# Two-layer modulated transformer with linear attention, head attention and expert routing

A Trainium2 kernel in raw Bass, and a series of changes to it. Each change is traced through the code, then its result is given.

The kernel runs two transformer layers over 4096 tokens as a series of blocks, and the printed diffs concern layer 1's attention block. There `token_pipeline` walks 32 tiles of 128 tokens (called tokens here): a stage of lag n handles token s-n at step s, with steps 0 to 7 unrolled, steps 8 to 31 in a `Fori` of six iterations of four, and the remaining steps unrolled behind it. Each engine runs its own stage list in order, and the `c_` semaphores count finished tokens between engines. Three PSUM banks are shared by unlike stages: `b_turn` (`ps[5]`) by the transposes, `b_o` (`ps[6]`) by `b_pv` and `b_lg`, and `b_v` (`ps[7]`) by `qkv` and `b_pr`. The Trainium skill's page "PSUM — Partial Sum Buffer" states that two engines must not use one bank and 32-partition quadrant at once, that ScalarE and VectorE queues are strict FIFO, and that matmuls start and complete in program order.

## The inputs

The reference program's inputs, by name, type and shape:

~~~text
L0_attn_x: float32 [8, 512, 256]
L0_attn_Wqkv: float32 [768, 256]
L0_attn_Wproj: float32 [256, 256]
L0_attn_bproj: float32 [256]
L0_ffn_centroids: float32 [8, 256]
L0_ffn_ln_g: float32 [8, 256]
L0_ffn_ln_b: float32 [8, 256]
L0_ffn_w1: float32 [8, 1024, 256]
L0_ffn_b1: float32 [8, 1024]
L0_ffn_w2: float32 [8, 256, 1024]
L0_ffn_b2: float32 [8, 256]
L0_c: float32 [8, 256]
L0_wmod: float32 [256, 1536]
L1_attn_Wq: float32 [256, 256]
L1_attn_Wk: float32 [256, 256]
L1_attn_Wv: float32 [256, 256]
L1_attn_Wfc: float32 [256, 256]
L1_ffn_Wg: float32 [256, 8]
L1_ffn_W1: float32 [8, 256, 512]
L1_ffn_W2: float32 [8, 512, 256]
L1_c: float32 [8, 256]
L1_wmod: float32 [256, 1536]
~~~

## The kernel

This version passes the check below. Parts that the changes do not touch are left out, as marked.

~~~python
from contextlib import ExitStack
import numpy as np
import concourse.bass as bass
from concourse import mybir
ALU = mybir.AluOpType
ACT = mybir.ActivationFunctionType
AX = mybir.AxisListType
F32 = mybir.dt.float32
I32 = mybir.dt.int32
U32 = mybir.dt.uint32
P = 128
B, S, D = 8, 512, 256
T = B * S
NT = T // P
TB = S // P
C = D // P
H, HD = 16, 16
E = 8
F0, F1 = 1024, 512
NTILE = NT + E - 1
CAP = T // E
LN_EPS = 1e-5
ATT_EPS = 1e-6
PROB_BITS = 30
SA, CA, GA, SB_, CB, GB = range(6)
def constants():
# ... lines 27 to 31 left out
    iota_e = np.tile(np.arange(E) - E, (P, 1))
    restart = np.tile((np.arange(E * NT) % NT != 0), (P, 1))
    tile_no = np.tile(np.arange(NTILE + 1), (P, 1))
# ... lines 35 to 38 left out
N_CONST = 4 * P + E + E * NT + NTILE + 1
def two_layer_kernel(nc, a, dbg=None):
    ctx = ExitStack()
    with ctx:
        def sbuf(name, cols, dt=F32):
            return ctx.enter_context(nc.sbuf_tensor(name, [P, cols], dt))
        def sem(name):
            return ctx.enter_context(nc.semaphore(name))
# ... lines 47 to 63 left out
        psall = ctx.enter_context(nc.psum_tensor("psall", [P, 8 * 512], F32))
# ... lines 65 to 84 left out
        mod_d = nc.dram_tensor("mod_rows", [B, 2 * 6 * D], F32).ap()
        slots_in = nc.dram_tensor("slots_in", [NTILE * P, D], F32).ap()
        slots_out = nc.dram_tensor("slots_out", [NTILE * P, D], F32).ap()
# ... lines 88 to 106 left out
        def settle(eng):
            eng.nop(nofuse=True)
        def bc_mid(ap, n):
            return ap.unsqueeze(1).broadcast_to([ap.shape[0], n, ap.shape[1]])
# ... lines 111 to 124 left out
            def _(eng):
                eng.dma_start(cT, a["cT"]).then_inc(s_c, 16)
                eng.dma_start(wmod, a["wmod"]).then_inc(s_c, 16)
                eng.dma_start(cst[:, :], a["consts"]).then_inc(s_cst, 16)
                eng.dma_start(x3, a["x"].rearrange("(t p) d -> p t d", p=P)).then_inc(s_x, 16)
                eng.wait_ge(s_z, 1)
                eng.dma_start(slots_in.rearrange("(j p) d -> p j d", p=P), bc_mid(zeros, NTILE)).then_inc(s_zero, 16)
                eng.dma_start(wlo[:, :], a["w1"]).then_inc(s_w1, 16)
                eng.wait_ge(s_mr, 1)
                eng.dma_start(mod_d, mr[0:B, :]).then_inc(s_md, 16)
                eng.wait_ge(s_md, 16)
                eng.wait_ge(s_zero, 16)
            @block.scalar
            def _(eng):
                eng.wait_ge(s_c, 32)
                eng.activation(sgm, cT, ACT.Exp, scale=-1.0).then_inc(s_e, 1)
            @block.vector
            def _(eng):
                ch = Chain(eng, "s_v0")
                eng.memset(zeros, 0.0).then_inc(s_z, 1)
                ch.put(eng.memset(eps_t[:, :], LN_EPS))
                ch.put(eng.memset(vs[:, :], 1.0))
                eng.wait_ge(s_e, 1)
                ch.do(eng.tensor_scalar(sgm, sgm, 1.0, None, ALU.add))
                ch.do(eng.reciprocal(sgm, sgm))
                eng.tensor_tensor(cT, cT, sgm, ALU.mult).then_inc(s_sc, 1)
                eng.wait_ge(s_mm, 1)
                for n in range(6):
                    ch.put(eng.tensor_copy(mr[0:B, n * 512:(n + 1) * 512], ps[n][0:B, :]))
                ch.put(eng.tensor_copy(modT[:, :], ps[6][:, 0:2 * 12 * B]))
                ch.sync()
                for part in (CA, CB):
                    ch.put(eng.tensor_scalar(mr3[0:B, :, part, :], mr3[0:B, :, part, :], 1.0, None, ALU.add))
                    ch.put(eng.tensor_scalar(modT4[:, :, 2 * part:2 * part + 2, :],
                                             modT4[:, :, 2 * part:2 * part + 2, :], 1.0, None, ALU.add))
                ga3, gs3 = (g[0:B, :].rearrange("p (l d) -> p l d", l=2) for g in (g_abs, g_sgn))
                for part in (GA, GB):
                    g = mr3[0:B, :, part, :]
                    ch.put(eng.tensor_scalar(gs3, g, 0.0, 2.0, ALU.is_ge, ALU.mult))
                    ch.do(eng.scalar_tensor_tensor(ga3, g, -1.0, g, ALU.mult, ALU.max))
                    ch.do(eng.tensor_scalar(ga3, ga3, 0.25, None, ALU.max))
                    ch.do(eng.scalar_tensor_tensor(g, gs3, -1.0, ga3, ALU.add, ALU.mult))
                eng.memset(small[:, 0:1], 0.0).then_inc(s_mr, 1)
            @block.tensor
            def _(eng):
                eng.wait_ge(s_sc, 1)
                c4 = cT.rearrange("p (l c b) -> p l c b", l=2, c=C)
                for l in range(2):
                    for n in range(3):
                        for c in range(C):
                            eng.matmul(ps[3 * l + n][0:B, :], c4[:, l, c, :], wmod[:, l, c, n * 512:(n + 1) * 512],
                                       start=c == 0, stop=c == C - 1)
                    for j in range(12):
                        for c in range(C):
                            last = eng.matmul(ps[6][:, (l * 12 + j) * B:(l * 12 + j + 1) * B],
                                              wmod[:, l, c, j * P:(j + 1) * P], c4[:, l, c, :],
                                              start=c == 0, stop=c == C - 1)
                last.then_inc(s_mm, 1)
# ... lines 183 to 219 left out
        def load_modbc(eng, parts):
            for n, (l, j) in enumerate(parts):
                eng.dma_start(modbc[:, :, n, :],
                              mod_rows4[:, l, j, :].unsqueeze(0).broadcast_to([P, B, D])).then_inc(s_modbc, 16)
        names = ("mv std n nT hT q kv eq ek phiq phik kvo kvm att oT pr xa mv2 std2 h hTT hT2 aff affc gp mv3 std3 n2")
        ev = {n: sem("a_" + n) for n in names.split()}
        with nc.Block() as block:
            @block.sync
            def _(eng):
                eng.dma_start(wqkv, a["wqkv0"]).then_inc(s_wa, 16)
                eng.dma_start(wproj, a["wproj0"]).then_inc(s_wa, 16)
                eng.dma_start(cent, a["cent"]).then_inc(s_wa, 16)
                eng.dma_start(bproj, a["bproj"].partition_broadcast(P)).then_inc(s_wa, 16)
                load_modbc(eng, [(0, GA), (0, CB), (0, SB_), (0, GB)])
                eng.wait_ge(s_wa, 64)
                eng.wait_ge(s_modbc, 64)
            @block.vector
            def _(eng):
# ... lines 238 to 242 left out
                with eng.Fori(0, B) as b:
# ... lines 244 to 249 left out
                    eng.wait_ge(ev["eq"], b + 1)
                    ch.do(eng.tensor_scalar(fq, fq, 1.0, None, ALU.min))
                    for c in range(C):
                        last = eng.scalar_tensor_tensor(fq3[:, c, :], ps[2 + c][:, :], 0.0, fq3[:, c, :], ALU.max, ALU.add)
                    last.then_inc(ev["phiq"], 1)
                    eng.wait_ge(ev["ek"], b * TB + TB)
                    ch.do(eng.tensor_scalar(fk, fk, 1.0, None, ALU.min))
                    for k in range(TB):
                        last = eng.scalar_tensor_tensor(fk3[:, k, :], ps[4 + k][:, 0:D], 0.0, fk3[:, k, :], ALU.max, ALU.add)
# ... lines 259 to 269 left out
                    for c in range(C):
                        last = eng.tensor_tensor(oT[:, c, :], ps[c][:, :], nb[:, c * S:(c + 1) * S], ALU.mult)
                    last.then_inc(ev["oT"], 1)
                    eng.wait_ge(ev["oT"], b + 1)
                    eng.wait_ge(ev["pr"], b + 1)
                    for q in range(2):
# ... lines 276 to 282 left out
                    ch.do(eng.tensor_tensor(xb, xb, nb3, ALU.add))
                    stats(eng, ch, xt).then_inc(ev["mv2"], 1)
                    eng.wait_ge(ev["std2"], b + 1)
                    ch.put(normalize(eng, ch, nbk, xt))
# ... lines 287 to 304 left out
            def _(eng):
                with eng.Fori(0, B) as b:
# ... lines 307 to 312 left out
                    for c in range(C):
                        last = eng.activation(hT[:, c, :], ps[c][:, :], ACT.Identity, scale=mT(CA, c), bias=mT(SA, c))
                    last.then_inc(ev["hT"], 1)
                    eng.wait_ge(ev["q"], b + 1)
                    for c in range(C):
                        last = eng.activation(fq3[:, c, :], ps[2 + c][:, :], ACT.Exp)
                    last.then_inc(ev["eq"], 1)
                    for k in range(TB):
                        eng.wait_ge(ev["kv"], b * TB + (k + 1))
                        eng.activation(vs4[:, k, :, 0:P], ps[4 + k][:, D:2 * D].rearrange("p (c n) -> p c n", c=C), ACT.Copy)
                        eng.activation(fk3[:, k, :], ps[4 + k][:, 0:D], ACT.Exp).then_inc(ev["ek"], 1)
                    eng.wait_ge(ev["mv2"], b + 1)
                    stddev(eng).then_inc(ev["std2"], 1)
                    eng.wait_ge(ev["mv3"], b + 1)
                    stddev(eng).then_inc(ev["std3"], 1)
                    eng.wait_ge(ev["hTT"], b + 1)
                    for c in range(C):
                        last = eng.activation(hT[:, c, :], ps[c][:, :], ACT.Copy)
                    last.then_inc(ev["hT2"], 1)
            @block.tensor
            def _(eng):
                eng.wait_ge(s_cst, 16)
                eng.wait_ge(s_wa, 64)
                with eng.Fori(0, B) as b:
# ... lines 337 to 340 left out
                    last.then_inc(ev["nT"], 1)
                    eng.wait_ge(ev["hT"], b + 1)
                    for j in range(C):
                        for c in range(C):
                            last = eng.matmul(ps[2 + j][:, :], wqkv[:, c, j * P:(j + 1) * P], hT[:, c, :], start=c == 0, stop=c == C - 1)
                    last.then_inc(ev["q"], 1)
                    for k in range(TB):
                        for c in range(C):
                            last = eng.matmul(ps[4 + k][:, :], hT[:, c, k * P:(k + 1) * P], wqkv[:, c, D:3 * D], start=c == 0, stop=c == C - 1)
                        last.then_inc(ev["kv"], 1)
                    eng.wait_ge(ev["phiq"], b + 1)
# ... lines 352 to 360 left out
                    last.then_inc(ev["att"], 1)
                    eng.wait_ge(ev["oT"], b + 1)
                    for k in range(TB):
                        for c in range(C):
                            last = eng.matmul(ps[6 + k // 2][:, (k % 2) * D:(k % 2 + 1) * D], oT[:, c, k * P:(k + 1) * P], wproj[:, c, :],
                                              start=c == 0, stop=c == C - 1)
                    last.then_inc(ev["pr"], 1)
# ... lines 368 to 373 left out
                    for k in range(TB):
                        for c in range(C):
                            last = eng.matmul(ps[2][:, k * E:(k + 1) * E], hT[:, c, k * P:(k + 1) * P], cent[:, c, :], start=c == 0, stop=c == C - 1)
                    last.then_inc(ev["aff"], 1)
        cv = Carve(whi)
# ... lines 379 to 398 left out
        def choose(eng, ch):
            ch.do(eng.tensor_reduce(mx, key3, AX.X, ALU.max))
            ch.do(eng.tensor_tensor(te(eqx), key3, bc_last(mx, E), ALU.is_ge))
            ch.do(eng.tensor_tensor(te(eqx), te(eqx), bc_mid(iota_e, NT), ALU.mult))
            ch.do(eng.tensor_reduce(amin, te(eqx), AX.X, ALU.min))
            return eng.tensor_tensor(te(onehot), bc_mid(iota_e, NT), bc_last(amin, E), ALU.is_equal)
        def place(eng, ch):
# ... lines 406 to 418 left out
            ch.do(eng.tensor_reduce(texp_f, te(cmp), AX.X, ALU.add))
            ch.put(eng.tensor_scalar(tile_expert[:, :], texp_f, float(E - 1), None, ALU.min))
            ch.sync()
        def scatter_rows(eng, first):
# ... lines 423 to 429 left out
            def _(eng):
                ch = Chain(eng, "s_vp")
                choose(eng, ch).then_inc(p_one, 1)
                eng.wait_ge(p_pre, 1)
                place(eng, ch)
                eng.memset(small[:, 0:1], 0.0).then_inc(p_plan, 1)
                eng.wait_ge(p_exp, 1)
                ch.do(eng.tensor_scalar(weight[:, :], weight[:, :], 1.0, None, ALU.add))
                ch.do(eng.reciprocal(weight[:, :], weight[:, :]))
            @block.scalar
            def _(eng):
                eng.wait_ge(p_one, 1)
                eng.activation(weight[:, :], mx, ACT.Exp, scale=-1.0).then_inc(p_exp, 1)
            @block.tensor
            def _(eng):
                eng.wait_ge(p_one, 1)
                prefix_pe(eng, onehot).then_inc(p_pre, 1)
            @block.gpsimd
            def _(eng):
                eng.wait_ge(p_plan, 1)
                scatter_rows(eng, 0)
        class Tile:
            def __init__(self, i, at):
                self.j, self.par, self.pairs = i * 2 + at, at % 2, i + at // 2
                self.static = isinstance(i, int)
            def after(self, n):
                return not self.static or self.j >= n
        def pipeline(eng, stages, head, count=NTILE):
            def step(i, at):
                for lag, stage in stages:
                    if not isinstance(i, int) or 0 <= at - lag < count:
                        stage(Tile(i, at - lag))
            for at in range(head):
                step(0, at)
            pairs = (count - head) // 2
            with eng.Fori(0, pairs) as i:
                for k in range(2):
                    step(i, head + k)
            for at in range(head + 2 * pairs, count + max(lag for lag, _ in stages)):
                step(0, at)
        def expert_stage(tag, cv, w_up, w_down, nf, prep_in, hidden_act, finish, waits):
# ... lines 471 to 485 left out
            with nc.Block() as block:
                @block.sync
                def _(eng):
                    waits(eng, "sync")
                    def load(t):
                        if t.after(2):
                            eng.wait_ge(e_["tin"], t.j - 1)
                        eng.dma_start(xin[t.par], in_d[bass.ds(t.j, 1)].rearrange("o p d -> p (o d)")).then_inc(s_in[t.par], 16)
                    pipeline(eng, [(0, load)], head)
                @block.gpsimd
                def _(eng):
                    def store(t):
                        eng.wait_ge(e_["out"], t.j + 1)
                        eng.dma_start(out_d[bass.ds(t.j, 1)].rearrange("o p d -> p (o d)"), fout[t.par]).then_inc(s_st[t.par], 16)
                    pipeline(eng, [(3, store)], head)
                    for par in range(2):
                        eng.wait_ge(s_st[par], 16 * ((NTILE + 1 - par) // 2))
                @block.tensor
                def _(eng):
                    waits(eng, "tensor")
                    def turn_in(t):
                        eng.wait_ge(s_in[t.par], (t.pairs + 1) * 16)
                        if t.after(1):
                            eng.wait_ge(e_["inT"], t.j)
                        for c in range(C):
                            last = eng.transpose(b_in[:, c * P:(c + 1) * P], xin[t.par][:, c * P:(c + 1) * P], ident)
                        last.then_inc(e_["tin"], 1)
                    def up(t):
                        e = expert_of(eng, t)
                        eng.wait_ge(e_["inT"], t.j + 1)
                        if t.after(1):
                            eng.wait_ge(e_["hid"], t.j)
                        for n in range(nbank):
# ... lines 519 to 523 left out
                    def turn(t):
                        eng.wait_ge(e_["hid"], t.j + 1)
                        if t.after(1):
                            eng.wait_ge(e_["act"], t.j)
                        for f in range(nf):
                            last = eng.transpose(b_tr[f // 4][:, (f % 4) * P:(f % 4 + 1) * P], hid[t.par][:, f * P:(f + 1) * P], ident)
                        last.then_inc(e_["tr"], 1)
                    def down(t):
                        e = expert_of(eng, t)
                        eng.wait_ge(e_["act"], t.j + 1)
                        if t.after(2):
                            eng.wait_ge(e_["out"], t.j - 1)
                        for f in range(nf):
# ... lines 537 to 542 left out
                def _(eng):
                    waits(eng, "scalar")
                    def act_in(t):
                        e = expert_of(eng, t)
                        eng.wait_ge(e_["tin"], t.j + 1)
                        if t.after(2):
                            eng.wait_ge(e_["up"], t.j - 1)
                        settle(eng)
                        prep_in(eng, e, inT[t.par], b_in).then_inc(e_["inT"], 1)
                    def act_hidden(t):
                        e = expert_of(eng, t)
                        eng.wait_ge(e_["tr"], t.j + 1)
                        if t.after(2):
                            eng.wait_ge(e_["dn"], t.j - 1)
                        settle(eng)
                        hidden_act(eng, e, hidT[t.par], b_tr).then_inc(e_["act"], 1)
                    pipeline(eng, [(0, act_in), (2, act_hidden)], head)
                @block.vector
                def _(eng):
                    waits(eng, "vector")
                    def copy_hidden(t):
                        eng.wait_ge(e_["up"], t.j + 1)
                        if t.after(2):
                            eng.wait_ge(e_["tr"], t.j - 1)
                        for n in range(nbank):
                            last = eng.tensor_copy(hid[t.par][:, n * 512:(n + 1) * 512], b_up[n][:, :])
                        last.then_inc(e_["hid"], 1)
                    def out_rows(t):
                        e = expert_of(eng, t)
                        eng.wait_ge(e_["dn"], t.j + 1)
                        if t.after(2):
                            eng.wait_ge(s_st[t.par], t.pairs * 16)
                        finish(eng, e, fout[t.par], b_dn[t.par]).then_inc(e_["out"], 1)
                    pipeline(eng, [(1, copy_hidden), (3, out_rows)], head)
# ... lines 577 to 581 left out
        def waits0(eng, who):
            if who == "sync":
# ... lines 584 to 587 left out
                eng.dma_start(b2bc, a["b2"].unsqueeze(0).broadcast_to([P, E, D])).then_inc(s_bias, 16)
            else:
                eng.wait_ge(s_bias, 64)
                if who == "tensor":
# ... lines 592 to 607 left out
        GR = P // 8
# ... lines 609 to 616 left out
        sc = cv(GR * 32)
        qkT = cv(4 * P)
        cw = Carve(wlo)
        cw(8192)
        qk16 = cw(4 * 8 * P).rearrange("p (n t) -> p n t", n=4 * 8)
        qg = cw(H * P).rearrange("p (t h) -> p t h", t=P)
        h1s, h1T, tmp1, tmp2 = cw(D), cw(D), cw(D), cw(D)
        vp = [cw(GR * (HD + 1)).rearrange("p (g n) -> p g n", g=GR) for _ in range(2)]
        fin = [vs[:, 0:D], vs[:, D:2 * D]]
        vrow, orow = vs[:, 2 * D:3 * D], vs[:, 3 * D:4 * D]
        oc = extra[:, 0:D].rearrange("p (g d) -> p g d", g=GR)
        ln1, ln2 = ((small[:, o:o + 6], small[:, o + 6:o + 8], small[:, o + 8:o + 9]) for o in (0, 16))
        mx1, rs1 = small[:, 32:48], small[:, 48:64]
        b_s = psall[:, 0:4 * 512].rearrange("p (g n) -> p g n", g=GR)
        b_qk, b_turn, b_o, b_v = ps[4], ps[5], ps[6], ps[7]
        b_pv = b_o[:, 0:GR * (HD + 1)].rearrange("p (g n) -> p g n", g=GR)
        b_lg = b_o[:, 480:480 + E]
        b_pr = b_v[:, D:2 * D]
        qk_d = [nc.dram_tensor(f"qk_turn{i}", [4 * P, P], F32).ap() for i in range(2)]
        v_d = [nc.dram_tensor(f"v_turn{i}", [P, D], F32).ap() for i in range(2)]
        o_d = [nc.dram_tensor(f"o_turn{i}", [P, D], F32).ap() for i in range(2)]
        class Token:
            def __init__(self, i, at):
                self.t, self.par, self.pairs, self.b = i * 4 + at, at % 2, i * 2 + at // 2, i + at // 4
                self.static = isinstance(i, int)
            def after(self, n):
                return not self.static or self.t >= n
            def wait(self, eng, s, ahead):
                if self.after(-ahead):
                    count = self.t + (ahead + 1)
                    eng.wait_ge(s, min(count, NT) if self.static else count)
        def token_pipeline(eng, stages):
            head = 8
            def step(i, at):
                for lag, stage in stages:
                    if not isinstance(i, int) or 0 <= at - lag < NT:
                        stage(Token(i, at - lag))
            for at in range(head):
                step(0, at)
            with eng.Fori(0, (NT - head) // 4) as i:
                for k in range(4):
                    step(i, head + k)
            for at in range(NT, NT + max(lag for lag, _ in stages)):
                step(0, at)
        names = "f mv1 rs1 n nT hT qkv qke qo ss comp msk sub ex et pv oc tO oT pr mv2 rs2 h h1r tH h1T lg key gi"
        c_ = {n: sem("c_" + n) for n in names.split()}
        s_gat = [sem(f"s_gat{i}") for i in range(2)]
        s_qst, s_qld, s_vld, s_ost, s_old = (sem(n) for n in ("s_qst", "s_qld", "s_vld", "s_ost", "s_old"))
        s_vone, s_ebz = sem("s_vone"), sem("s_ebz")
        with nc.Block() as block:
            @block.sync
            def _(eng):
                eng.dma_start(wqkv1, a["wqkv1"]).then_inc(s_wa, 16)
                eng.dma_start(wfc, a["wfc"]).then_inc(s_wa, 16)
                eng.dma_start(wg, a["wg"]).then_inc(s_wa, 16)
                eng.dma_start(mask, a["mask"]).then_inc(s_wa, 16)
                load_modbc(eng, [(0, GB), (1, GA), (1, CB), (1, SB_)])
                eng.dma_start(wlo[:, 0:8192], a["W1"]).then_inc(s_l1w, 16)
                def turn_qkv(t):
                    eng.wait_ge(c_["qke"], t.t + 1)
                    eng.dma_start(qk_d[t.par].rearrange("(c p) t -> p c t", p=P), qkT.rearrange("p (c t) -> p c t", c=4)).then_inc(s_qst, 16)
                    if t.after(2):
                        eng.wait_ge(s_vld, t.t * 16 - 16)
                    eng.dma_start(v_d[t.par], vrow).then_inc(s_qst, 16)
                    eng.wait_ge(s_qst, t.t * 32 + 32)
                    if t.after(1):
                        eng.wait_ge(c_["ss"], t.t)
                    eng.dma_start(qk16[0:HD], qk_d[t.par].rearrange("(n d) t -> d n t", d=HD)).then_inc(s_qld, 16)
                def load_v(t):
                    if t.after(2):
                        eng.wait_ge(c_["pv"], t.t - 1)
                    else:
                        eng.wait_ge(s_vone, 1)
                    eng.dma_start(vp[t.par][:, :, 0:HD], v_d[t.par].rearrange("(g t) (h d) -> (t h) g d", g=GR, d=HD)
                                  ).then_inc(s_vld, 16)
                def turn_o(t):
                    eng.wait_ge(c_["oc"], t.t + 1)
                    eng.dma_start(o_d[t.par].rearrange("(g t) (h d) -> (t h) g d", g=GR, d=HD), oc).then_inc(s_ost, 16)
                    eng.wait_ge(s_ost, t.t * 16 + 16)
                    if t.after(1):
                        eng.wait_ge(c_["tO"], t.t)
                    eng.dma_start(orow, o_d[t.par]).then_inc(s_old, 16)
                token_pipeline(eng, [(1, turn_qkv), (2, load_v), (4, turn_o)])
            @block.gpsimd
            def _(eng):
                eng.memset(vp[0][:, :, HD:HD + 1], 1.0)
                eng.memset(vp[1][:, :, HD:HD + 1], 1.0).then_inc(s_vone, 1)
                eng.memset(ebd[0], 0.0)
                eng.memset(ebd[1], 0.0).then_inc(s_ebz, 1)
                eng.wait_ge(s_wa, 128)
                def gather(t):
                    if t.after(2):
                        eng.wait_ge(c_["f"], t.t - 1)
                    eng.tensor_copy(idx[t.par][:, :], slot_i[:, bass.ds(t.t, 1)]).then_inc(c_["gi"], 1)
                    eng.wait_ge(c_["gi"], t.t + 1)
                    settle(eng)
                    eng.indirect_dma_start(fin[t.par], None, slots_out, bass.IndirectOffsetOnAxis(idx[t.par][:, :].bitcast(U32), 0),
                                           bounds_check=NTILE * P - 1, oob_is_err=False).then_inc(s_gat[t.par], 16)
                def mask_scores(t):
                    eng.wait_ge(c_["comp"], t.t + 1)
                    s3 = sc.rearrange("p (g n) -> p g n", n=32)
                    eng.tensor_tensor(s3, s3, bc_mid(mask, GR), ALU.add).then_inc(c_["msk"], 1)
                token_pipeline(eng, [(0, gather), (3, mask_scores)])
            @block.vector
            def _(eng):
                ch = {}
                eng.wait_ge(s_modbc, 128)
                s_d = {n: sem("cd_" + n) for n in "t1 x1 b1 t2 x2 b2 n2a n2b mx rc".split()}
                def then(t, name, ins):
                    ins.then_inc(s_d[name], 1)
# ... lines 727 to 742 left out
                def add_attention(t):
                    eng.wait_ge(c_["pr"], t.t + 1)
                    then(t, "t2", eng.tensor_tensor(tmp2, b_pr, mb(t, 1), ALU.mult))
                    then(t, "x2", eng.tensor_tensor(xt(t), xt(t), tmp2, ALU.add))
                    moments(t, ln2, "b2", "mv2")
                def norm1(t):
                    eng.wait_ge(c_["rs1"], t.t + 1)
                    if t.after(1):
                        eng.wait_ge(c_["nT"], t.t)
                    eng.tensor_scalar(n1, xt(t), ln1[1][:, 0:1], ln1[2], ALU.subtract, ALU.mult).then_inc(c_["n"], 1)
                def norm2(t):
                    eng.wait_ge(c_["rs2"], t.t + 1)
                    if t.after(1):
                        eng.wait_ge(c_["h1r"], t.t)
                        eng.wait_ge(c_["tH"], t.t)
# ... lines 758 to 760 left out
                def keep_logits(t):
                    eng.wait_ge(c_["lg"], t.t + 1)
                    settle(eng)
                    eng.tensor_copy(key3[:, bass.ds(t.t, 1), :].rearrange("p o e -> p (o e)"), b_lg).then_inc(c_["key"], 1)
                def sub_max(t):
                    s3 = sc.rearrange("p (g n) -> p g n", n=32)
# ... lines 767 to 769 left out
                def turn_exp(t):
                    eng.wait_ge(c_["ex"], t.t + 1)
                    if t.after(2):
                        eng.wait_ge(c_["pv"], t.t - 1)
                    else:
                        eng.wait_ge(s_ebz, 1)
                    for q in range(4):
# ... lines 777 to 779 left out
                def divide(t):
                    eng.wait_ge(c_["pv"], t.t + 1)
                    if t.after(1):
                        eng.wait_ge(s_ost, t.t * 16)
                    then(t, "rc", eng.reciprocal(rs1, b_pv[:, :, HD]))
                    eng.tensor_tensor(oc, b_pv[:, :, 0:HD], bc_last(rs1, HD), ALU.mult).then_inc(c_["oc"], 1)
                token_pipeline(eng, [(7, keep_logits), (1, add_experts), (6, add_attention), (1, norm1), (6, norm2),
                                     (3, sub_max), (3, turn_exp), (4, divide)])
            @block.scalar
            def _(eng):
                s_l = [sem("ca_l1"), sem("ca_l2")]
                def rstd_of(t, n, ln, mv_name, done):
                    eng.wait_ge(c_[mv_name], t.t + 1)
                    eng.activation(ln[2], ln[1][:, 1:2], ACT.Ln, bias=eps_t[:, :]).then_inc(s_l[n], 1)
                    eng.wait_ge(s_l[n], t.t + 1)
                    eng.activation(ln[2], ln[2], ACT.Exp, scale=-0.5).then_inc(c_[done], 1)
                def rstd1(t):
                    rstd_of(t, 0, ln1, "mv1", "rs1")
                def rstd2(t):
                    rstd_of(t, 1, ln2, "mv2", "rs2")
                def shift_h(t):
                    eng.wait_ge(c_["nT"], t.t + 1)
                    if t.after(1):
                        eng.wait_ge(c_["qkv"], t.t)
                    settle(eng)
                    for c in range(C):
                        last = eng.activation(hTk[:, c * P:(c + 1) * P], b_turn[:, c * P:(c + 1) * P], ACT.Identity,
                                              scale=modT4[:, 1, 2 * CA + c, bass.ds(t.b, 1)], bias=modT4[:, 1, 2 * SA + c, bass.ds(t.b, 1)])
                    last.then_inc(c_["hT"], 1)
                def copy_oT(t):
                    eng.wait_ge(c_["tO"], t.t + 1)
                    if t.after(1):
                        eng.wait_ge(c_["pr"], t.t)
                    eng.activation(oTk, b_turn[:, D:2 * D], ACT.Copy).then_inc(c_["oT"], 1)
                def compact(t):
                    eng.wait_ge(c_["ss"], t.t + 1)
                    if t.after(1):
                        eng.wait_ge(c_["et"], t.t)
                    for q in range(4):
                        rows_q = slice(32 * q, 32 * q + 32)
                        last = eng.activation(sc[rows_q, :].rearrange("p (g n) -> p g n", n=32), b_s[rows_q, :, 32 * q:32 * q + 32], ACT.Copy)
                    last.then_inc(c_["comp"], 1)
                def order_q(t):
                    eng.wait_ge(s_qld, t.t * 16 + 16)
                    if t.after(1):
                        eng.wait_ge(c_["ss"], t.t)
                    eng.activation(qg[0:HD], qk16[0:HD, 0:H, :].rearrange("p h t -> p t h"), ACT.Copy).then_inc(c_["qo"], 1)
                def keep_qkv(t):
                    eng.wait_ge(c_["qkv"], t.t + 1)
                    if t.after(1):
                        eng.wait_ge(s_qst, t.t * 32)
                    eng.activation(qkT, b_qk[:, :], ACT.Copy)
                    eng.activation(vrow, b_v[:, 0:D], ACT.Copy).then_inc(c_["qke"], 1)
                def keep_h(t):
                    eng.wait_ge(c_["h"], t.t + 1)
                    settle(eng)
                    eng.activation(rows3[:, bass.ds(t.t, 1), :].rearrange("p o d -> p (o d)"), h1s, ACT.Copy).then_inc(c_["h1r"], 1)
                    eng.wait_ge(c_["tH"], t.t + 1)
                    if t.after(1):
                        eng.wait_ge(c_["lg"], t.t)
                    eng.activation(h1T, b_turn[:, 0:D], ACT.Copy).then_inc(c_["h1T"], 1)
                def exps(t):
                    eng.wait_ge(c_["sub"], t.t + 1)
                    eng.activation(sc, sc, ACT.Exp, scale=HD ** -0.5).then_inc(c_["ex"], 1)
                token_pipeline(eng, [(3, compact), (5, copy_oT), (1, rstd1), (1, shift_h), (6, rstd2), (1, keep_qkv), (6, keep_h), (2, order_q), (3, exps)])
            @block.tensor
            def _(eng):
                eng.wait_ge(s_wa, 128)
                def scores(t):
                    eng.wait_ge(c_["qo"], t.t + 1)
                    if t.after(1):
                        eng.wait_ge(c_["comp"], t.t)
                    for g in range(GR):
                        q = qg[0:HD, 8 * g:8 * g + 8, :].rearrange("p t h -> p (t h)")
                        k = qk16[0:HD, H:2 * H, 8 * g:8 * g + 8].rearrange("p h t -> p t h")
                        last = eng.matmul(b_s[:, g, :], q, k, start=True, stop=True)
                    last.then_inc(c_["ss"], 1)
                def turn_n(t):
                    eng.wait_ge(c_["n"], t.t + 1)
                    t.wait(eng, c_["oT"], -4)
                    for c in range(C):
                        last = eng.transpose(b_turn[:, c * P:(c + 1) * P], n1[:, c * P:(c + 1) * P], ident)
                    last.then_inc(c_["nT"], 1)
                def turn_o(t):
                    eng.wait_ge(s_old, t.t * 16 + 16)
                    t.wait(eng, c_["h1T"], -2)
                    for c in range(C):
                        last = eng.transpose(b_turn[:, D + c * P:D + (c + 1) * P], orow[:, c * P:(c + 1) * P], ident)
                    last.then_inc(c_["tO"], 1)
                def qkv(t):
                    eng.wait_ge(c_["hT"], t.t + 1)
                    if t.after(1):
                        eng.wait_ge(c_["qke"], t.t)
                    t.wait(eng, c_["mv2"], -5)
                    for m in range(4):
                        for c in range(C):
                            eng.matmul(b_qk[:, m * P:(m + 1) * P], wqkv1[:, c, m * P:(m + 1) * P], hTk[:, c * P:(c + 1) * P], start=c == 0, stop=c == C - 1)
                    for c in range(C):
                        last = eng.matmul(b_v[:, 0:D], hTk[:, c * P:(c + 1) * P], wqkv1[:, c, 2 * D:3 * D], start=c == 0, stop=c == C - 1)
                    last.then_inc(c_["qkv"], 1)
                def turn_h(t):
                    eng.wait_ge(c_["h"], t.t + 1)
                    t.wait(eng, c_["hT"], 5)
                    for c in range(C):
                        last = eng.transpose(b_turn[:, c * P:(c + 1) * P], h1s[:, c * P:(c + 1) * P], ident)
                    last.then_inc(c_["tH"], 1)
                def weigh(t):
                    eng.wait_ge(c_["et"], t.t + 1)
                    eng.wait_ge(s_vld, t.t * 16 + 16)
                    if t.after(1):
                        eng.wait_ge(c_["oc"], t.t)
                    t.wait(eng, c_["key"], -3)
                    for g in range(GR):
                        last = eng.matmul(b_pv[:, g, :], ebd[t.par][:, g, :], vp[t.par][:, g, :], start=True, stop=True)
                    last.then_inc(c_["pv"], 1)
                def project(t):
                    eng.wait_ge(c_["oT"], t.t + 1)
                    t.wait(eng, c_["qke"], 4)
                    for c in range(C):
                        last = eng.matmul(b_pr, oTk[:, c * P:(c + 1) * P], wfc[:, c, :], start=c == 0, stop=c == C - 1)
                    last.then_inc(c_["pr"], 1)
                def logits(t):
                    eng.wait_ge(c_["h1T"], t.t + 1)
                    t.wait(eng, c_["oc"], 2)
                    for c in range(C):
                        last = eng.matmul(b_lg, h1T[:, c * P:(c + 1) * P], wg[:, c, :], start=c == 0, stop=c == C - 1)
                    last.then_inc(c_["lg"], 1)
                token_pipeline(eng, [(7, logits), (5, turn_o), (1, turn_n), (1, qkv), (4, weigh), (6, turn_h), (5, project), (2, scores)])
        q_sub, q_exp, q_part, q_cnt, q_gt, q_ng, q_eq, q_pe, q_one, q_pre, q_plan = (
            sem("q_" + n) for n in "sub exp part cnt gt ng eq pe one pre plan".split())
        thr_f, cand_f = thr.bitcast(F32), cand.bitcast(F32)
        with nc.Block() as block:
            @block.sync
            def _(eng):
                eng.dma_start(wlo[:, 8192:16384], a["W2"]).then_inc(s_l1w, 16)
            @block.vector
            def _(eng):
                ch = Chain(eng, "s_vq")
                ch.do(eng.tensor_reduce(mx, key3, AX.X, ALU.max))
                eng.tensor_tensor(key3, key3, bc_last(mx, E), ALU.subtract).then_inc(q_sub, 1)
                eng.wait_ge(q_exp, 1)
                ch.do(eng.tensor_reduce(mx, key3, AX.X, ALU.add))
                ch.do(eng.reciprocal(mx, mx))
                ch.do(eng.tensor_tensor(key3, key3, bc_last(mx, E), ALU.mult))
                ch.put(eng.memset(thr, 0))
                ch.put(eng.memset(bit, 1 << (PROB_BITS - 1)))
                ch.sync()
                with eng.Fori(0, PROB_BITS) as i:
                    ch.loop(i, 5)
                    ch.do(eng.tensor_tensor(cand, thr, bit, ALU.bitwise_or))
                    ch.do(eng.tensor_tensor(te(tmp), key3, bc_mid(cand_f, NT), ALU.is_ge))
                    eng.tensor_reduce(part, te(tmp).rearrange("p t e -> p e t"), AX.X, ALU.add).then_inc(q_part, 1)
                    eng.wait_ge(q_cnt, i + 1)
                    ch.do(eng.scalar_tensor_tensor(add_i, ps[0][:, 0:E], float(CAP), bit, ALU.is_ge, ALU.mult))
                    ch.put(eng.tensor_tensor(thr, thr, add_i, ALU.bitwise_or))
# ... lines 935 to 947 left out
                ch.do(eng.tensor_reduce(anyt, te(sel), AX.X, ALU.max))
                ch.do(eng.tensor_tensor(tmp, key[:, :], sel, ALU.mult))
                ch.do(eng.scalar_tensor_tensor(tmp, sel, -1.0, tmp, ALU.add, ALU.add))
                ch.do(eng.tensor_tensor(te(tmp), te(tmp), bc_last(anyt, E), ALU.mult))
                ch.do(eng.tensor_scalar(anyt, anyt, -1.0, 1.0, ALU.mult, ALU.add))
                ch.do(eng.tensor_tensor(key3, key3, bc_last(anyt, E), ALU.mult))
                ch.do(eng.tensor_tensor(key[:, :], key[:, :], tmp, ALU.add))
                choose(eng, ch).then_inc(q_one, 1)
                ch.put(eng.tensor_copy(weight[:, :], mx))
# ... lines 957 to 960 left out
            def _(eng):
                eng.wait_ge(q_sub, 1)
                eng.activation(key[:, :], key[:, :], ACT.Exp).then_inc(q_exp, 1)
            @block.tensor
            def _(eng):
                with eng.Fori(0, PROB_BITS) as i:
                    eng.wait_ge(q_part, i + 1)
                    eng.matmul(ps[0][:, 0:E], ones, part, start=True, stop=True).then_inc(q_cnt, 1)
                eng.wait_ge(q_gt, 1)
                eng.matmul(ps[2][:, 0:E], ones, part, start=True, stop=True)
                eng.wait_ge(q_eq, 1)
                prefix_pe(eng, sel).then_inc(q_pe, 1)
                eng.wait_ge(q_one, 1)
                prefix_pe(eng, onehot).then_inc(q_pre, 1)
            @block.gpsimd
            def _(eng):
                eng.wait_ge(q_plan, 1)
                scatter_rows(eng, NT)
# ... lines 979 to 996 left out
            def _(eng):
                eng.dma_start(gb1, mod_rows4[:, 1, GB, :].unsqueeze(0).broadcast_to([P, B, D])).then_inc(z_gb, 16)
                out_b = a["out"].rearrange("(b k p) d -> b p k d", k=TB, p=P)
                with eng.Fori(0, B) as b:
                    eng.wait_ge(z_f, b * TB + (TB + 1))
                    eng.dma_start(out_b[bass.ds(b, 1)].rearrange("o p k d -> p (o k) d"), x3[:, bass.ds(b * TB, TB), :]).then_inc(z_out, 16)
                eng.wait_ge(z_out, 16 * B)
            @block.gpsimd
            def _(eng):
                with eng.Fori(0, B) as b:
                    for k in range(TB):
                        eng.wait_ge(z_f, b * TB + 1)
                        eng.tensor_copy(idx[k % 2][:, :], slot_i[:, bass.ds(b * TB + k, 1)]).then_inc(z_gi, 1)
                        eng.wait_ge(z_gi, b * TB + (k + 1))
                        settle(eng)
                        eng.indirect_dma_start(fr[k], None, slots_out, bass.IndirectOffsetOnAxis(idx[k % 2][:, :].bitcast(U32), 0),
                                               bounds_check=NTILE * P - 1, oob_is_err=False).then_inc(z_gat[k], 16)
                        if k >= 1:
                            eng.wait_ge(z_gat[k - 1], b * 16 + 16)
            @block.vector
            def _(eng):
                ch = Chain(eng, "s_vz")
                eng.memset(small[:, 0:1], 0.0).then_inc(z_f, 1)
                eng.wait_ge(z_gb, 16)
                with eng.Fori(0, B) as b:
                    ch.loop(b, TB)
                    for k in range(TB):
                        xk = x3[:, bass.ds(b * TB + k, 1), :].rearrange("p o d -> p (o d)")
                        eng.wait_ge(z_gat[k], b * 16 + 16)
                        ch.do(eng.scalar_tensor_tensor(fr[k], fr[k], weight[:, bass.ds(b * TB + k, 1)],
                                                       gb1[:, bass.ds(b, 1), :].rearrange("p o d -> p (o d)"), ALU.mult, ALU.mult))
                        eng.tensor_tensor(xk, xk, fr[k], ALU.add).then_inc(z_f, 1)
                    ch.end(B)
def kernel(L0_attn_x, L0_attn_Wqkv, L0_attn_Wproj, L0_attn_bproj, L0_ffn_centroids, L0_ffn_ln_g, L0_ffn_ln_b,
# ... lines 1031 to 1038 left out
    def turned(w):
        return np.swapaxes(np.asarray(w), -1, -2)
# ... lines 1041 to 1064 left out
    for name, arr in arrays.items():
        arr = np.ascontiguousarray(arr)
        feed["in_" + name] = arr
        aps[name] = nc.dram_tensor("in_" + name, arr.shape, mybir.dt.from_np(arr.dtype), kind="ExternalInput").ap()
    aps["out"] = nc.dram_tensor("out", [T, D], F32, kind="ExternalOutput").ap()
# ... lines 1070 to 1073 left out
~~~

## The check

Each version is built for the chip and then run in the instruction-level simulator with its race detector on. The run must end, and the outputs must be finite and agree with the reference within bounds. A version can fail by a data race (a PSUM bank conflict among them), a semaphore race, a deadlock, NaN or inf, wrong values, a read of memory that it has not written, or a refusal by the build. The simulator fills memory that was never written with NaN and refuses most reads of bytes that still belong to an earlier tile.

## Change 1, to the kernel above

~~~diff
--- before.py
+++ after.py
@@ -841,7 +841,7 @@
                 def exps(t):
                     eng.wait_ge(c_["sub"], t.t + 1)
                     eng.activation(sc, sc, ACT.Exp, scale=HD ** -0.5).then_inc(c_["ex"], 1)
-                token_pipeline(eng, [(3, compact), (5, copy_oT), (1, rstd1), (1, shift_h), (6, rstd2), (1, keep_qkv), (6, keep_h), (2, order_q), (3, exps)])
+                token_pipeline(eng, [(3, compact), (1, rstd1), (6, rstd2), (5, copy_oT), (1, shift_h), (2, order_q), (1, keep_qkv), (6, keep_h), (3, exps)])
             @block.tensor
             def _(eng):
                 eng.wait_ge(s_wa, 128)
@@ -856,7 +856,10 @@
                     last.then_inc(c_["ss"], 1)
                 def turn_n(t):
                     eng.wait_ge(c_["n"], t.t + 1)
-                    t.wait(eng, c_["oT"], -4)
+                    if t.after(1):
+                        eng.wait_ge(c_["hT"], t.t)
+                    if t.after(6):
+                        eng.wait_ge(c_["h1T"], t.t - 5)
                     for c in range(C):
                         last = eng.transpose(b_turn[:, c * P:(c + 1) * P], n1[:, c * P:(c + 1) * P], ident)
                     last.then_inc(c_["nT"], 1)
~~~

The change reorders the stages of the scalar engine's `token_pipeline` and replaces `turn_n`'s wait on `c_["oT"]` with waits on `c_["hT"]` and `c_["h1T"]`. Two things are to be checked: whether `copy_oT` has finished reading the `b_turn` bank before `turn_n` writes to it, and whether the new scalar stage order leaves no cycle of waits with the tensor, vector and sync engines.

At step 5 the tensor list issues `turn_o` for token 0, which fills the upper half of `b_turn`, and then `turn_n` for token 4, which writes the lower half of that bank. `copy_oT` for token 0 starts when `c_["tO"]` is 1 and reads `b_turn[:, D:2*D]` on 128 partitions.

For token 4 `turn_n` waits for `c_["n"]` at 5 and `c_["hT"]` at 4; `t.after(6)` is false. The 4 is reached by `shift_h` in step 4. The 5 comes from `norm1`, which waits for `rstd1` of token 4, and the new list has `rstd1` in front of `copy_oT`. Both counts can be reached before `copy_oT` has run, so the transposes may write during its read.

As to a circle, at step s `rstd2` needs token s-6's `project`, issued in step s-1 behind that token's `copy_oT`. `order_q` needs token s-2's load, which follows `keep_qkv` of step s-1. Both look one step back and no circle closes. The unordered use of bank 5 is a data race.

Verdict: it fails with a data race.

Result: the version failed with a data race.

~~~text
PsumBankConflict: PSUM bank conflict (core 0): Activation READ(psall) and the earlier PE WRITE(psall) both use PSUM bank 5, partitions 0-31, and nothing orders them: the earlier instruction is PE instruction #1484 and engine Activation is only synchronized with PE instructions through #1482. Two engines may not access one 2048-byte PSUM bank within the same 32-partition quadrant at the same time, reads included and whether or not their bytes overlap (here partitions 0-127 on PE and 0-127 on Activation): the bank is one single-ported RAM per partition and the hardware does not arbitrate. On trn2 the NEFF runs to completion and NRT reports TRAINIUM_NC_ERROR_TYPE_PSUM_COLLISION (NRT_EXEC_COMPLETED_WITH_ERR, code 1004), a colliding read can return corrupted data and a colliding Activation or DVE write is mostly dropped; measured for every pairing of a PE write, an Activation read or write and a DVE read or write in one block, clean across quadrants and across banks. Order the two with a semaphore wait, or put them on different banks. (neuron-cc's scheduler fences such pairs, in a pass concourse does not run; Tile serializes the accesses to each PSUM bank.)
[cut]
~~~

## Change 2, to the kernel above

~~~diff
--- before.py
+++ after.py
@@ -682,13 +682,12 @@
                     if t.after(1):
                         eng.wait_ge(c_["ss"], t.t)
                     eng.dma_start(qk16[0:HD], qk_d[t.par].rearrange("(n d) t -> d n t", d=HD)).then_inc(s_qld, 16)
-                def load_v(t):
                     if t.after(2):
                         eng.wait_ge(c_["pv"], t.t - 1)
                     else:
                         eng.wait_ge(s_vone, 1)
                     eng.dma_start(vp[t.par][:, :, 0:HD], v_d[t.par].rearrange("(g t) (h d) -> (t h) g d", g=GR, d=HD)
-                                  ).then_inc(s_vld, 16)
+                                  ).then_inc(s_qld, 16)
                 def turn_o(t):
                     eng.wait_ge(c_["oc"], t.t + 1)
                     eng.dma_start(o_d[t.par].rearrange("(g t) (h d) -> (t h) g d", g=GR, d=HD), oc).then_inc(s_ost, 16)
@@ -696,7 +695,7 @@
                     if t.after(1):
                         eng.wait_ge(c_["tO"], t.t)
                     eng.dma_start(orow, o_d[t.par]).then_inc(s_old, 16)
-                token_pipeline(eng, [(1, turn_qkv), (2, load_v), (4, turn_o)])
+                token_pipeline(eng, [(1, turn_qkv), (3, turn_o)])
             @block.gpsimd
             def _(eng):
                 eng.memset(vp[0][:, :, HD:HD + 1], 1.0)
~~~

The change folds `load_v` into `turn_qkv`, lets its DMA increment `s_qld` instead of `s_vld`, and moves `turn_o` on the sync engine from lag 4 to lag 3. Two things are to be checked: whether the `s_qld` count that `order_q` waits for means that its token's `qk16` has landed, and whether the `s_vld` counts awaited in `turn_qkv` and `weigh` are reached.

For token 0 `turn_qkv` issues the `qk16[0:HD]` load and, after `s_vone`, the `vp[t.par]` load. Both now carry `.then_inc(s_qld, 16)`, and no wait for the first load's completion stands between them. `order_q` for token 0 waits for `t.t * 16 + 16` = 16, while the two loads bring 32. The Trainium skill's page "DMA: Bandwidth & Descriptors" states that each engine a DMA uses adds its own 1 to the semaphore after its data has landed, independently of the other engines, so two DMAs in flight on one semaphore can fill the count between them. A 16 made of both loads' increments passes the wait while part of `qk16` is missing.

`turn_qkv` for token 2 waits for `s_vld` at 2 * 16 - 16 = 16, and `weigh` for token 0 waits for 16. The diff takes away the `.then_inc(s_vld, 16)` that met them, so both would stall. They stand in steps 3 and 4, while `order_q` of token 0 stands in step 2. The semaphore race on `s_qld` is met first.

Verdict: it fails with a semaphore race.

Result: the version failed with a semaphore race.

~~~text
SemaphoreRace: Activation (I-4422) waits for semaphore $197 s_qld >= 16, which can be met by SP (I-3228) (incremented it to 16) and also by SP (I-3230) (incremented it to 32): on hardware the wait may pass after either.
~~~

## Change 3, to the kernel above

~~~diff
--- before.py
+++ after.py
@@ -641,10 +641,6 @@
                 self.static = isinstance(i, int)
             def after(self, n):
                 return not self.static or self.t >= n
-            def wait(self, eng, s, ahead):
-                if self.after(-ahead):
-                    count = self.t + (ahead + 1)
-                    eng.wait_ge(s, min(count, NT) if self.static else count)
         def token_pipeline(eng, stages):
             head = 8
             def step(i, at):
@@ -841,7 +837,7 @@
                 def exps(t):
                     eng.wait_ge(c_["sub"], t.t + 1)
                     eng.activation(sc, sc, ACT.Exp, scale=HD ** -0.5).then_inc(c_["ex"], 1)
-                token_pipeline(eng, [(3, compact), (5, copy_oT), (1, rstd1), (1, shift_h), (6, rstd2), (1, keep_qkv), (6, keep_h), (2, order_q), (3, exps)])
+                token_pipeline(eng, [(3, compact), (1, rstd1), (6, rstd2), (5, copy_oT), (1, shift_h), (2, order_q), (1, keep_qkv), (6, keep_h), (3, exps)])
             @block.tensor
             def _(eng):
                 eng.wait_ge(s_wa, 128)
@@ -856,13 +852,17 @@
                     last.then_inc(c_["ss"], 1)
                 def turn_n(t):
                     eng.wait_ge(c_["n"], t.t + 1)
-                    t.wait(eng, c_["oT"], -4)
+                    if t.after(1):
+                        eng.wait_ge(c_["hT"], t.t)
+                    if t.after(6):
+                        eng.wait_ge(c_["h1T"], t.t - 5)
                     for c in range(C):
                         last = eng.transpose(b_turn[:, c * P:(c + 1) * P], n1[:, c * P:(c + 1) * P], ident)
                     last.then_inc(c_["nT"], 1)
                 def turn_o(t):
                     eng.wait_ge(s_old, t.t * 16 + 16)
-                    t.wait(eng, c_["h1T"], -2)
+                    if t.after(1):
+                        eng.wait_ge(c_["oT"], t.t)
                     for c in range(C):
                         last = eng.transpose(b_turn[:, D + c * P:D + (c + 1) * P], orow[:, c * P:(c + 1) * P], ident)
                     last.then_inc(c_["tO"], 1)
@@ -870,7 +870,6 @@
                     eng.wait_ge(c_["hT"], t.t + 1)
                     if t.after(1):
                         eng.wait_ge(c_["qke"], t.t)
-                    t.wait(eng, c_["mv2"], -5)
                     for m in range(4):
                         for c in range(C):
                             eng.matmul(b_qk[:, m * P:(m + 1) * P], wqkv1[:, c, m * P:(m + 1) * P], hTk[:, c * P:(c + 1) * P], start=c == 0, stop=c == C - 1)
@@ -879,7 +878,6 @@
                     last.then_inc(c_["qkv"], 1)
                 def turn_h(t):
                     eng.wait_ge(c_["h"], t.t + 1)
-                    t.wait(eng, c_["hT"], 5)
                     for c in range(C):
                         last = eng.transpose(b_turn[:, c * P:(c + 1) * P], h1s[:, c * P:(c + 1) * P], ident)
                     last.then_inc(c_["tH"], 1)
@@ -888,23 +886,24 @@
                     eng.wait_ge(s_vld, t.t * 16 + 16)
                     if t.after(1):
                         eng.wait_ge(c_["oc"], t.t)
-                    t.wait(eng, c_["key"], -3)
                     for g in range(GR):
                         last = eng.matmul(b_pv[:, g, :], ebd[t.par][:, g, :], vp[t.par][:, g, :], start=True, stop=True)
                     last.then_inc(c_["pv"], 1)
                 def project(t):
                     eng.wait_ge(c_["oT"], t.t + 1)
-                    t.wait(eng, c_["qke"], 4)
+                    if t.after(1):
+                        eng.wait_ge(c_["mv2"], t.t)
                     for c in range(C):
                         last = eng.matmul(b_pr, oTk[:, c * P:(c + 1) * P], wfc[:, c, :], start=c == 0, stop=c == C - 1)
                     last.then_inc(c_["pr"], 1)
                 def logits(t):
                     eng.wait_ge(c_["h1T"], t.t + 1)
-                    t.wait(eng, c_["oc"], 2)
+                    if t.after(1):
+                        eng.wait_ge(c_["key"], t.t)
                     for c in range(C):
                         last = eng.matmul(b_lg, h1T[:, c * P:(c + 1) * P], wg[:, c, :], start=c == 0, stop=c == C - 1)
                     last.then_inc(c_["lg"], 1)
-                token_pipeline(eng, [(7, logits), (5, turn_o), (1, turn_n), (1, qkv), (4, weigh), (6, turn_h), (5, project), (2, scores)])
+                token_pipeline(eng, [(1, turn_n), (5, turn_o), (1, qkv), (6, turn_h), (4, weigh), (5, project), (6, logits), (2, scores)])
         q_sub, q_exp, q_part, q_cnt, q_gt, q_ng, q_eq, q_pe, q_one, q_pre, q_plan = (
             sem("q_" + n) for n in "sub exp part cnt gt ng eq pe one pre plan".split())
         thr_f, cand_f = thr.bitcast(F32), cand.bitcast(F32)
~~~

The change removes `Token.wait`, drops or replaces the tensor engine's waits that used it, and reorders the scalar and tensor stages, with `logits` at lag 6. Two things are to be checked: whether `weigh` and `logits` write bank `b_o` only while neither `divide` nor `keep_logits` reads it, and whether `turn_n` writes bank `b_turn` only after `copy_oT` has read it.

At step s the new tensor list runs `weigh` for token s-4, `project` for s-5 and `logits` for s-6. `weigh` follows `turn_n`, whose `c_["n"]` comes from `norm1` behind `keep_logits`. `logits` waits for `c_["h1T"]` and `c_["key"]`, neither of which covers `divide` of token s-4 reading `b_pv` in the same bank. That pair is unordered from step 6, the first `logits`.

In step s-1 `copy_oT` of token s-6 stands before `shift_h` of token s-2, and `turn_n` of token s-1 waits for `c_["hT"]` at s-1. The `b_turn` read is over before that write.

Bank 7 breaks already in step 5. `qkv` of token 4 writes `b_v[:, 0:D]`, which `keep_qkv` of token 4 then reads into `vrow`. `weigh` of token 1 waits for counts of earlier steps. `project` of token 0 then writes `b_pr`, the bank's other half, after `c_["oT"]` at 1 alone. `copy_oT` stands before `keep_qkv` in the scalar list, so the write can meet the read: a data race.

Verdict: it fails with a data race.

Result: the version failed with a data race.

~~~text
PsumBankConflict: PSUM bank conflict (core 0): PE WRITE(psall) and the earlier Activation READ(psall) both use PSUM bank 7, partitions 0-31, and nothing orders them: the earlier instruction is Activation instruction #577 and engine PE is only synchronized with Activation instructions through #574. Two engines may not access one 2048-byte PSUM bank within the same 32-partition quadrant at the same time, reads included and whether or not their bytes overlap (here partitions 0-127 on Activation and 0-127 on PE): the bank is one single-ported RAM per partition and the hardware does not arbitrate. On trn2 the NEFF runs to completion and NRT reports TRAINIUM_NC_ERROR_TYPE_PSUM_COLLISION (NRT_EXEC_COMPLETED_WITH_ERR, code 1004), a colliding read can return corrupted data and a colliding Activation or DVE write is mostly dropped; measured for every pairing of a PE write, an Activation read or write and a DVE read or write in one block, clean across quadrants and across banks. Order the two with a semaphore wait, or put them on different banks. (neuron-cc's scheduler fences such pairs, in a pass concourse does not run; Tile serializes the accesses to each PSUM bank.)
[cut]
~~~

## Change 4, to the kernel above

~~~diff
--- before.py
+++ after.py
@@ -862,7 +862,8 @@
                     last.then_inc(c_["nT"], 1)
                 def turn_o(t):
                     eng.wait_ge(s_old, t.t * 16 + 16)
-                    t.wait(eng, c_["h1T"], -2)
+                    if t.after(1):
+                        eng.wait_ge(c_["oT"], t.t)
                     for c in range(C):
                         last = eng.transpose(b_turn[:, D + c * P:D + (c + 1) * P], orow[:, c * P:(c + 1) * P], ident)
                     last.then_inc(c_["tO"], 1)
@@ -870,7 +871,6 @@
                     eng.wait_ge(c_["hT"], t.t + 1)
                     if t.after(1):
                         eng.wait_ge(c_["qke"], t.t)
-                    t.wait(eng, c_["mv2"], -5)
                     for m in range(4):
                         for c in range(C):
                             eng.matmul(b_qk[:, m * P:(m + 1) * P], wqkv1[:, c, m * P:(m + 1) * P], hTk[:, c * P:(c + 1) * P], start=c == 0, stop=c == C - 1)
@@ -879,7 +879,6 @@
                     last.then_inc(c_["qkv"], 1)
                 def turn_h(t):
                     eng.wait_ge(c_["h"], t.t + 1)
-                    t.wait(eng, c_["hT"], 5)
                     for c in range(C):
                         last = eng.transpose(b_turn[:, c * P:(c + 1) * P], h1s[:, c * P:(c + 1) * P], ident)
                     last.then_inc(c_["tH"], 1)
~~~

The change makes `turn_o` wait on `c_["oT"]` instead of `c_["h1T"]`, and removes `qkv`'s wait on `c_["mv2"]` and `turn_h`'s on `c_["hT"]`. Two things are to be checked: whether `add_attention` has finished reading `b_pr` before `qkv` writes the same bank through `b_v`, and whether `keep_h` and `shift_h` have finished reading `b_turn` before `turn_o` and `turn_h` write there.

At step s `add_attention` reads `b_pr` for token s-6 and `qkv` writes `b_v[:, 0:D]` for token s-1, both in `ps[7]`. The vector list has `add_attention` before `norm1` of token s-1, and VectorE's queue is strict FIFO, so `c_["n"]` reaches s after that read. `turn_n` waits for this s and stands before `qkv`. The first pair is tokens 0 and 5 in step 6, the last tokens 26 and 31 in step 32.

In step s-1 `keep_h` of token s-7 reads `b_turn`. Step s of the tensor list opens with `logits` of token s-7, which waits for `c_["h1T"]` at s-6, the end of that read; `turn_o` and `turn_h` come later in the list.

`shift_h` of token s-1 is awaited by `qkv` with `c_["hT"]` at s, and `turn_h` stands behind `qkv`. `turn_o` has the `qkv` of step s-1 before it, which waited for `shift_h` of token s-2. Matmuls start and complete in program order, so these waits cover the later writes.

Verdict: it passes the check.

Result: the version passed the check.

## Change 5, to the kernel above

~~~diff
--- before.py
+++ after.py
@@ -879,7 +879,6 @@
                     last.then_inc(c_["qkv"], 1)
                 def turn_h(t):
                     eng.wait_ge(c_["h"], t.t + 1)
-                    t.wait(eng, c_["hT"], 5)
                     for c in range(C):
                         last = eng.transpose(b_turn[:, c * P:(c + 1) * P], h1s[:, c * P:(c + 1) * P], ident)
                     last.then_inc(c_["tH"], 1)
~~~

The change removes the wait on `c_["hT"]` from `turn_h`, which leaves its wait on `c_["h"]` as the only one in that stage. Two things are to be checked: whether `shift_h` has finished reading `b_turn[:, 0:D]` before `turn_h` overwrites it, and whether that order also holds in the steps that `token_pipeline` unrolls before and after its `Fori`.

At step s the tensor list issues `turn_n` and `qkv` for token s-1, `weigh` for token s-4 and then `turn_h` for token s-6. `shift_h` of token s-1 reads `b_turn[:, c * P:(c + 1) * P]` and ends with `last.then_inc(c_["hT"], 1)`. `qkv` holds `eng.wait_ge(c_["hT"], t.t + 1)`, which is s for token s-1. The removed line asked for token s-6 plus 6, also s. The tensor engine has therefore passed that count before it comes to `turn_h`, and its matmuls start and complete in program order, so the transposes follow the read.

In the unrolled head the first `turn_h` is token 0 in step 6, behind `qkv` of token 5 with its wait for 6. Step 7 pairs token 1 with token 6 and the count 7. Behind the `Fori`, step 32 pairs `turn_h` of token 26 with `qkv` of token 31 and the count 32. Steps 33 to 37 run `turn_h` for tokens 27 to 31; `shift_h` had its last token, 31, in step 32, and `qkv` has already waited for all 32.

Verdict: it passes the check.

Result: the version passed the check.

## Change 6, on top of change 5

~~~diff
--- before.py
+++ after.py
@@ -870,7 +870,6 @@
                     eng.wait_ge(c_["hT"], t.t + 1)
                     if t.after(1):
                         eng.wait_ge(c_["qke"], t.t)
-                    t.wait(eng, c_["mv2"], -5)
                     for m in range(4):
                         for c in range(C):
                             eng.matmul(b_qk[:, m * P:(m + 1) * P], wqkv1[:, c, m * P:(m + 1) * P], hTk[:, c * P:(c + 1) * P], start=c == 0, stop=c == C - 1)
~~~

The change removes the wait on `c_["mv2"]` from `qkv`, which keeps its waits on `c_["hT"]` and `c_["qke"]`. Two things are to be checked: whether `add_attention` has finished reading `b_pr` before `qkv` writes `b_v[:, 0:D]` in the same bank, and whether that order holds both in the unrolled head of `token_pipeline` and across the iterations of its `Fori`.

`project` of token s-6 writes `b_pr` in step s-1, and `add_attention` reads it in step s with `eng.tensor_tensor(tmp2, b_pr, mb(t, 1), ALU.mult)`. In step s `qkv` of token s-1 writes `b_v[:, 0:D]` in the same bank. The vector list runs `(6, add_attention), (1, norm1)`, so the read stands before `norm1` of token s-1 on a strict FIFO queue. That `norm1` brings `c_["n"]` to s, `turn_n` waits for s, and `qkv` stands behind `turn_n` and waits for `c_["hT"]` at s as well. The write therefore follows the read.

In the head `project` begins in step 5, so the first pairs are `add_attention` of token 0 with `qkv` of token 5 in step 6, and tokens 1 and 6 in step 7. In the `Fori` step 8 + 4i + k pairs token 2 + 4i + k with token 7 + 4i + k. Both lists run k from 0 to 3 in order, and k = 0 follows k = 3 of the iteration before, so the lag of five tokens is the same in all six iterations. The last `qkv`, token 31 in step 32, follows `add_attention` of token 26.

Verdict: it passes the check.

Result: the version passed the check.

## Change 7, on top of change 4

~~~diff
--- before.py
+++ after.py
@@ -856,7 +856,10 @@
                     last.then_inc(c_["ss"], 1)
                 def turn_n(t):
                     eng.wait_ge(c_["n"], t.t + 1)
-                    t.wait(eng, c_["oT"], -4)
+                    if t.after(1):
+                        eng.wait_ge(c_["hT"], t.t)
+                    if t.after(6):
+                        eng.wait_ge(c_["h1T"], t.t - 5)
                     for c in range(C):
                         last = eng.transpose(b_turn[:, c * P:(c + 1) * P], n1[:, c * P:(c + 1) * P], ident)
                     last.then_inc(c_["nT"], 1)
@@ -871,6 +874,7 @@
                     eng.wait_ge(c_["hT"], t.t + 1)
                     if t.after(1):
                         eng.wait_ge(c_["qke"], t.t)
+                    t.wait(eng, c_["mv2"], -5)
                     for m in range(4):
                         for c in range(C):
                             eng.matmul(b_qk[:, m * P:(m + 1) * P], wqkv1[:, c, m * P:(m + 1) * P], hTk[:, c * P:(c + 1) * P], start=c == 0, stop=c == C - 1)
@@ -879,6 +883,7 @@
                     last.then_inc(c_["qkv"], 1)
                 def turn_h(t):
                     eng.wait_ge(c_["h"], t.t + 1)
+                    t.wait(eng, c_["hT"], 5)
                     for c in range(C):
                         last = eng.transpose(b_turn[:, c * P:(c + 1) * P], h1s[:, c * P:(c + 1) * P], ident)
                     last.then_inc(c_["tH"], 1)
~~~

The change replaces `turn_n`'s wait on `c_["oT"]` with waits on `c_["hT"]` and `c_["h1T"]`, and restores `qkv`'s wait on `c_["mv2"]` and `turn_h`'s on `c_["hT"]`. Two things are to be checked: whether `keep_h` has finished reading `b_turn` before `turn_o` writes its upper half, and whether `copy_oT` has finished reading that bank before `turn_n` writes its lower half.

In step s-1 `keep_h` reads `b_turn[:, 0:D]` for token s-7 and increments `c_["h1T"]`. In step s the tensor list starts with `logits` of token s-7, whose `eng.wait_ge(c_["h1T"], t.t + 1)` asks for s-6. `turn_o` of token s-5 comes next, so its write of the upper half follows that read. `logits` runs in steps 7 to 38 and covers each `turn_o` that has a `keep_h` before it.

`copy_oT` reads the upper half for token s-5 in step s, and `turn_n` writes the lower half for token s-1. The scalar list is `(5, copy_oT), (1, rstd1)`, and ScalarE's queue is strict FIFO, so `c_["rs1"]` reaches s only after `copy_oT`. `norm1` waits for that s, and `turn_n` waits for `norm1` through `c_["n"]` at s. Step 5 shows it first, with tokens 0 and 4.

The two restored waits close no circle. `c_["mv2"]` at s-5 comes from `add_attention`, which `norm1` stands behind, and `c_["hT"]` at s is the count `qkv` already asks for.

Verdict: it passes the check.

Result: the version passed the check.
